# A change to a kernel

A Trainium2 kernel in Tile. Each change is traced through the code before it is run; then its result is given, and at the end why.

## The inputs

From the reference program:

~~~python
kernel_name = 'mk_hybrid_d1_jaxref_r8_e87bd2'
~~~

The reference program's inputs, by name, type and shape:

~~~text
L0_attn_a_hidden_state: float32 [1, 1024, 512]
L0_attn_a_wq: float32 [512, 512]
L0_attn_a_bq: float32 [512]
L0_attn_a_wk: float32 [512, 128]
L0_attn_a_bk: float32 [128]
L0_attn_a_wv: float32 [512, 128]
L0_attn_a_bv: float32 [128]
L0_attn_a_wo: float32 [512, 512]
L0_attn_a_bo: float32 [512]
L0_attn_b_scales_q: float32 [4, 4096]
L0_attn_b_scales_k: float32 [4, 1024]
L0_attn_b_scales_v: float32 [4, 1024]
L0_attn_b_scales_o: float32 [32, 512]
L0_attn_b_qw_q: int32 [512, 4096]
L0_attn_b_qw_k: int32 [512, 1024]
L0_attn_b_qw_v: int32 [512, 1024]
L0_attn_b_qw_o: int32 [4096, 512]
L0_ffn_W_base: float32 [512, 512]
L0_ffn_b_base: float32 [512]
L0_ffn_W_router: float32 [8, 512]
L0_ffn_A: float32 [8, 16, 512]
L0_ffn_B: float32 [8, 512, 16]
~~~

## The kernel

This version passes the check below. Parts that the changes do not touch are left out, as marked.

~~~python
from contextlib import ExitStack
import numpy as np
import concourse.bass as bass
import concourse.tile as tile
from concourse import mybir
from concourse.bass import ts
from concourse.masks import make_identity
from concourse._compat import with_exitstack
F32 = mybir.dt.float32
F32R = mybir.dt.float32r
BF16 = mybir.dt.bfloat16
I32 = mybir.dt.int32
# ... lines 13 to 15 left out
PSUM = bass.MemoryType.PSUM
P = 128
S = 1024
C = 512
NC_ = C // P
NT = S // P
EPS = 1e-5
BIG = 3.0e38
G = 8
J = 4
DA = 16
DB = 128
ZERO = 8.0
E = 8
R = 16
# ... lines 31 to 59 left out
):
    nc = tc.nc
    def pool(stack, name, bufs=1, space=None):
        kw = {} if space is None else {"space": space}
        return stack.enter_context(tc.tile_pool(name=name, bufs=bufs, **kw))
    const = pool(ctx, "const")
    x_v = x.rearrange("(a p h) c -> p a h c", p=P, h=2)
    out_v = out.rearrange("(a p h) c -> p a h c", p=P, h=2)
    x_sb = const.tile([P, 4, 2, C], F32, name="x_sb")
    for a in range(4):
        nc.sync.dma_start(x_sb[:, a], x_v[:, a])
    ident = const.tile([P, P], F32, name="ident")
    make_identity(nc, ident)
    eps_t = const.tile([P, 1], F32, name="eps_t")
# ... lines 74 to 76 left out
    nc.gpsimd.affine_select(
# ... lines 78 to 80 left out
        fill=-BIG,
        base=0,
# ... lines 83 to 85 left out
    ident_bf = const.tile([P, P], BF16, name="ident_bf")
    nc.gpsimd.tensor_copy(ident_bf, ident)
    ident_r = const.tile([P, P], F32R, name="ident_r")
    nc.gpsimd.tensor_copy(ident_r, ident)
    causal_bf = const.tile([P, P], BF16, name="causal_bf")
    nc.gpsimd.tensor_copy(causal_bf, causal)
    order = const.tile([P, 1, E], F32, name="order")
# ... lines 93 to 110 stand in the diff
        turn[0] += 1
        if turn[0] % 2:
# ... lines 113 to 165 stand in the diff
            big = pool(ph, "a_big")
            wq_in = wp.tile([P, NC_, C], F32, name="wq_in")
            wq_n = wp.tile([P, NC_, NC_, P], F32, name="wq_n")
            wk_n = wp.tile([P, NC_, G * DA], F32, name="wk_n")
            wv_n = wp.tile([P, NC_, G * DA], F32, name="wv_n")
            wo_n = wp.tile([P, NC_, C], F32, name="wo_n")
            nc.sync.dma_start(wk_n, wk.rearrange("(c p) o -> p c o", p=P))
            nc.sync.dma_start(wq_in, wq.rearrange("(c p) o -> p c o", p=P))
            nc.sync.dma_start(wv_n, wv.rearrange("(c p) o -> p c o", p=P))
            by_head = wq_in.rearrange("p k (j x) -> p k j x", j=J)
            for c in range(NC_):
                dst = wq_n[:, c].rearrange("p k (j x) -> p k j x", j=J)
                (nc.scalar.copy if c < 2 else nc.gpsimd.tensor_copy)(dst, by_head[:, :, :, ts(c, 32)])
            bq_sb = wp.tile([P, NC_], F32, name="bq_sb")
# ... lines 180 to 183 left out
            bv_b = wp.tile([P, G * DA], F32, name="bv_b")
            nc.gpsimd.dma_start(bv_b, bv.partition_broadcast(P))
            bo_b = wp.tile([P, 1, C], F32, name="bo_b")
            nc.gpsimd.dma_start(bo_b[:, 0, :], bo.partition_broadcast(P))
            NS = 3
            ks = [big.tile([P, S], F32R, name=f"ks{i}") for i in range(NS)]
            qs = [big.tile([P, 2, S], F32R, name=f"qs{i}") for i in range(NS)]
            ms_q = [big.tile([P, 2, S], F32R, name=f"ms_q{i}") for i in range(2)]
            ones = big.tile([P, P], F32R, name="ones")
            nc.gpsimd.memset(ones.bitcast(F32), 0.0)
            for r in (0, 64):
                nc.gpsimd.memset(ones[r : r + 2].bitcast(F32), 1.0)
            for i in range(2):
                nc.gpsimd.memset(ms_q[i].bitcast(F32), 0.0)
# ... lines 198 to 204 stand in the diff
            st_ps = pool(ph, "a_st_ps", 4, PSUM)
            av_ps = pool(ph, "a_av_ps", 1, PSUM)
            def split(hl, tok, w, bias, between=lambda: None):
                pp = st_ps.tile([P, C], F32, tag="st", name="pp")
                for c in range(NC_):
                    nc.tensor.matmul(pp, w(c), xT[:, c, tok], start=(c == 0), stop=(c == NC_ - 1))
                    between()
                nc.scalar.activation(hl[:, 0, tok], pp, AF.Identity, bias=bias)
                nc.vector.scalar_tensor_tensor(
                    hl[:, 1, tok], pp, bias, hl[:, 0, tok].bitcast(F32), ALU.add, ALU.subtract
                )
            k_hl = big.tile([P, 2, S], F32R, name="k_hl")
            q_hls = {}
            def queries(c, half, *between):
                if half == 0:
                    q_hls[c] = work.tile([P, 2, S], F32R, tag="q_hl", name="q_hl")
                split(q_hls[c], ts(half, C), lambda k: wq_n[:, c, k], bq_sb[:, c : c + 1], *between)
# ... lines 222 to 237 left out
            def values(t):
                pv = st_ps.tile([P, C], F32, tag="st", name="pv")
                for c in range(NC_):
                    nc.tensor.matmul(
                        pv[:, : G * DA],
                        xT[:, c, ts(t, P)],
                        wv_n[:, c, :],
                        start=(c == 0),
                        stop=(c == NC_ - 1),
                    )
                nc.vector.tensor_tensor(
                    v_sb[:, t, :, :DA],
                    pv[:, : G * DA].rearrange("p (g d) -> p g d", d=DA),
                    bv_b.rearrange("p (g d) -> p g d", d=DA),
                    ALU.add,
                )
            PAIRS = G * J // 2
            ms, large, o_sbs = {}, {}, {}
            def half_score(i, rows):
                pair, jj, t, half = i // 32, i // 16 % 2, i // 2 % 8, i % 2
# ... lines 258 to 268 left out
                at = 16 * half + 8 * jj + t
# ... lines 270 to 281 left out
                    mp = st_ps.tile([P, C], F32, tag="st", name="mp")
# ... lines 283 to 293 left out
            def exponentials(pair, kt, u, rows):
                if u == 0:
                    pTs[pair, kt] = work.tile([P, 4, C], F32, tag="pT", name="pT", bufs=3)
                st = st_ps.tile([P, C], F32, tag="st", name="st")
# ... lines 298 to 336 left out
            def tail(pair, oT):
# ... lines 338 to 340 left out
                pt = st_ps.tile([P, 4, P], F32, tag="st", name="pt")
                for i in range(4):
                    nc.tensor.transpose(pt[:, i, :], oT[:, ts(i, P)], ident)
                by = pt.rearrange("p t (j h e) -> p h t j e", j=2, h=2)
# ... lines 345 to 355 left out
            def project_out(a, h):
                py = st_ps.tile([P, C], F32, tag="st", name="py")
                for c in range(NC_):
                    nc.tensor.matmul(
                        py,
                        o_sbs[a][:, 4 * h + c, :],
                        wo_n[:, c, :],
                        start=(c == 0),
                        stop=(c == NC_ - 1),
                    )
                nc.vector.tensor_tensor(x_sb[:, a, h, :], x_sb[:, a, h, :], py, ALU.add)
            for half in range(2):
                split(k_hl, ts(half, C), lambda k: wk_n[:, k, :], bk_sb)
            for half in range(2):
                queries(0, half)
            stack_keys(0, nc.gpsimd)
            for pair in range(2):
# ... lines 373 to 378 stand in the diff
                    x_sb[:, a], x_sb[:, a], bo_b.to_broadcast([P, 2, C]), ALU.add
                )
            LEAD = 40
            n_score = 0
            low, high = slice(0, 64), slice(64, 128)
            def next_score(rows):
                nonlocal n_score
                n_score += 1
                if n_score <= 32 * PAIRS:
                    yield from half_score(n_score - 1, rows)
            def scores(n):
                for _ in range(n // 2):
                    side_by_side(next_score(low), next_score(high))
            with tc.manual_schedule(engines={mybir.EngineType.PE}):
                for t in range(NT):
                    values(t)
                scores(4)
                for half in range(2):
# ... lines 397 to 401 left out
                for pair in range(PAIRS):
                    for kt in range(NT):
                        side_by_side(
# ... lines 405 to 411 left out
                            chain(*[exponentials(pair, kt, u, high) for u in (0, 1, 3)]),
# ... lines 413 to 418 left out
                        if kt == 3:
                            for item in tails:
                                tail(*item)
                            tails.clear()
                        if kt in (5, 7) and pair % 4 == 0 and pair:
                            project_out(pair // 4 - 1, (kt - 5) // 2)
                        if kt == 7 and pair + NS < PAIRS:
                            if (pair + NS) % 2 == 0:
                                stack_keys((pair + NS) // 2, nc.sync)
                            stack_queries(pair + NS)
# ... lines 429 to 476 stand in the diff
                nc.vector.tensor_reduce(f, eq, AX.X, ALU.max)
                nc.vector.tensor_tensor(hot, eq, f.to_broadcast(wide), ALU.is_equal)
                return m, hot
            m1, hot1 = top(lg, 1)
            rest, gone = small("rest"), small("gone")
            nc.vector.tensor_scalar(rest, hot1, -1.0, 1.0, ALU.mult, ALU.add)
            nc.vector.tensor_tensor(rest, rest, lg, ALU.mult)
            nc.vector.tensor_scalar_mul(gone, hot1, -BIG)
            nc.vector.tensor_tensor(rest, rest, gone, ALU.add)
            m2, hot2 = top(rest, 2)
            ex, p1, p2 = small("ex", 1), small("p1", 1), small("p2", 1)
            nc.vector.tensor_tensor(ex, m2, m1, ALU.subtract)
            nc.scalar.activation(ex, ex, AF.Exp)
            nc.vector.tensor_scalar_add(p1, ex, 1.0)
            nc.vector.reciprocal(p1, p1)
            nc.vector.tensor_scalar_mul(p1, p1, 2.0)
# ... lines 493 to 528 stand in the diff
            sc_ps = pool(ph, "b_sc_ps", 1, PSUM)
            ac_ps = pool(ph, "b_ac_ps", 5, PSUM)
            v_sb = one.tile([P, NT, G * DB], F32, name="v_sb")
# ... lines 532 to 540 stand in the diff
                dst = r if len(rows.shape) == 2 else r.rearrange("p (c o) -> p c o", o=rows.shape[2])
                nc.sync.dma_start(dst, rows)
                nc.gpsimd.tensor_scalar_add(w, r, -ZERO)
                return w
            def input_weights(kind, qw, n):
                rows = qw[:, ts(n, DB)].rearrange("(c p) o -> p c o", p=P)
                return whole_numbers(kind, rows, NC_ * DB).rearrange("p (c o) -> p c o", o=DB)
            wks = {0: input_weights("k", qwk, 0)}
            wqs = {0: input_weights("q", qwq, 0)}
            wvs = {0: input_weights("k", qwv, 0)}
# ... lines 551 to 554 left out
            q_sc = one.tile([P, NC_, G * J], F32, name="q_sc")
            k_sc = one.tile([P, NC_, G], F32, name="k_sc")
# ... lines 557 to 562 left out
            so_n = s_n[: G * J, C:]
# ... lines 564 to 567 left out
            def scales():
                tp = ac_ps.tile([P, C], F32, tag="acc", name="tp")
                nc.tensor.transpose(tp[:, :P], sq_n, ident)
                nc.scalar.copy(q_sc, tp[:, :P].rearrange("p (c n) -> p c n", c=NC_))
                for rows, dst in ((sk_n, k_sc), (sv_n, v_sc)):
                    tp = ac_ps.tile([P, C], F32, tag="acc", name="tp")
                    nc.tensor.transpose(tp[:, : NC_ * G], rows, ident[: NC_ * G, : NC_ * G])
                    nc.scalar.copy(dst, tp[:, : NC_ * G].rearrange("p (c n) -> p c n", c=NC_))
                tp = ac_ps.tile([P, C], F32, tag="acc", name="tp")
                for c in range(NC_):
                    nc.tensor.transpose(
# ... lines 579 to 592 stand in the diff
                done = next(item[2], None)
                if done is None:
                    lane.remove(item)
                    return 0
                item[1] -= done
                return done
            credit = {id(short): 0, id(long): 0}
            def fill(lane, ns):
                credit[id(lane)] += ns
                while lane and credit[id(lane)] > 0:
                    credit[id(lane)] -= advance(lane, lane[0])
                if not lane:
                    credit[id(lane)] = 0
            def drain():
                while short or long:
                    fill(short, 4 * FAST)
                    fill(long, SLOW)
            def complete(name):
                for lane in (short, long):
                    for item in [q for q in lane if q[0] == name]:
                        while item in lane:
                            advance(lane, item)
            def left(lane):
                return sum(item[1] for item in lane)
# ... lines 617 to 623 stand in the diff
                    pp = ac_ps.tile([P, C], F32, tag="acc", name="pp")
                    exact(pp, w[:, c], x_hl[:, 0, c, tok], x_hl[:, 1, c, tok])
                    if c == 0:
                        nc.scalar.activation(acc, pp, AF.Copy, scale=scale(c))
# ... lines 628 to 635 stand in the diff
                    turned = work.tile([P, C], F32, tag="turned", name="turned")
                    nc.sync.dma_start(turned[0:64], acc[64:128])
                    nc.sync.dma_start(turned[64:128], acc[0:64])
                    eng.tensor_tensor(dst[:, tok], acc, cos_sb[:, tok], ALU.mult)
                    eng.tensor_tensor(turned, turned, sin_sb[:, tok], ALU.mult)
                    eng.tensor_tensor(dst[:, tok], dst[:, tok], turned, ALU.add)
                    yield 0
            def keys(g):
                kTs[g] = work.tile([P, S], F32, tag="kT", name=f"kT_{g}")
# ... lines 645 to 651 stand in the diff
                for half in range(2):
                    yield from scaled(vT[:, ts(half, C)], w, lambda c: v_sc[:, c, g : g + 1], half)
                long.append([("v", g), 4 * FAST, turned_values(g, vT)])
            def turned_values(g, vT):
                for half in range(2):
                    tp = ac_ps.tile([P, 4, P], F32, tag="acc", name="tp")
                    for i in range(4):
                        nc.tensor.transpose(tp[:, i, :], vT[:, ts(4 * half + i, P)], ident)
                    nc.scalar.copy(v_sb[:, ts(half, 4), ts(g, DB)], tp)
                    yield 2 * FAST
# ... lines 662 to 668 stand in the diff
                    nc.tensor.matmul(
# ... lines 670 to 684 stand in the diff
            place = {
                0: xT[:, 0, : 4 * P],
                2: xT[:, 0:2].rearrange("p c o -> p (c o)")[:, 4 * P : 16 * P],
                3: xT[:, 2:4].rearrange("p c o -> p (c o)"),
                1: one.tile([P, 8 * P], F32, name="pT_1"),
            }
            place = {k: v.rearrange("p (k o) -> p k o", o=2 * P) for k, v in place.items()}
            def transposed(n, t, p, k0):
                pT = place[t // 2]
                k1 = min(k0 + 4, t + 1)
                tp = ac_ps.tile([P, 4, P], F32, tag="acc", name="tp")
                for k in range(k0, k1):
                    nc.tensor.transpose(tp[:, k - k0, :].bitcast(F32R), p[:, ts(k, P)], ident_r)
                nc.scalar.copy(pT[:, k0:k1, ts(t % 2, P)], tp[:, : k1 - k0, :])
            def context(n, which):
                g = n // J
                pc = ac_ps.tile([P, C], F32, tag="acc", name="pc")
                for i, pair in enumerate(SETS[which]):
                    for k in range(2 * pair + 2):
                        lo = P if k == 2 * pair + 1 else 0
                        nc.tensor.matmul(
                            pc[:, 2 * P * i + lo : 2 * P * (i + 1)],
                            v_sb[:, k, ts(g, DB)],
                            place[pair][:, k, lo:],
                            start=(k == 0),
                            stop=(k == 2 * pair + 1),
                        )
                        if k % 2:
# ... lines 713 to 719 stand in the diff
                short.append([("o", n, which), 8 * FAST, project_out(n, which)])
            HALVES = 4
            def project_out(n, which):
                hl = halves[n, which]
                first, second = SETS[which]
                for c in range(NC_):
                    if c == NC_ - 1:
                        del halves[n, which]
                    py = ac_ps.tile([P, C], F32, tag="acc", name="py")
                    exact(py, wos[n][:, ts(c, P)], hl[:, 0], hl[:, 1])
                    y = yT[:, c].rearrange("p (i o) -> p i o", o=2 * P)
                    y = y[:, first : second + 1 : second - first]
                    py = py.rearrange("p (i o) -> p i o", o=2 * P)
                    scale = o_sc[:, c, n : n + 1]
                    if n == 0:
                        nc.scalar.activation(y, py, AF.Copy, scale=scale)
                    else:
                        nc.vector.scalar_tensor_tensor(y, py, scale, y, ALU.mult, ALU.add)
                    yield 2 * FAST
            HEADS = G * J
            LAG = 3
            LATER = 16 * FAST, 36 * P * SLOW // C
# ... lines 742 to 754 stand in the diff
                    which = int(t // 2 in SETS[1])
                    if part == 0:
                        complete(("c", n - 1, which))
                    if part == 0 or t >= 4:
                        transposed(n, t, p, 4 * part)
                    if part:
                        lagging.pop(0)
                        seen[n, which] = seen.get((n, which), 0) + 1
                        if seen[n, which] == 4:
                            complete(("v", n // J))
                            cost = 18 * P * SLOW // C
                            long.append([("c", n, which), cost, context(n, which)])
                for n in range(HEADS):
                    g, j = n // J, n % J
                    if n + 1 < HEADS:
# ... lines 770 to 776 stand in the diff
                        wvs[g + 1] = input_weights("k", qwv, g + 1)
                        short.append([("v", g + 1), 16 * FAST, values(g + 1)])
                    shares = [
# ... lines 780 to 790 stand in the diff
                            behind(1)
                        fill(long, shares[1])
                    complete(("q", n + 1))
                    if j == J - 1:
                        complete(("k", g + 1))
                while lagging:
                    behind(0)
                    fill(short, shares[0])
                    behind(1)
# ... lines 800 to 821 stand in the diff
    )
    freqs = np.arange(S, dtype=np.float32)[:, None] * inv.astype(np.float32)
    emb = np.concatenate([freqs, freqs], axis=-1).astype(np.float32).T
    share = float(DB) ** -0.25
# ... lines 826 to 829 left out
def kernel(**inputs):
    import concourse.bacc as _bacc
    import concourse.tile as _tile
    from concourse import mybir as _mybir
    from concourse.bass_utils import run_bass_kernel_spmd as _run
# ... lines 835 to 866 left out
    for name, v in given.items():
        v = np.ascontiguousarray(v)
        arrays[f"in_{name}_dram"] = v
        args.append(
            nc.dram_tensor(f"in_{name}_dram", v.shape, _mybir.dt.from_np(v.dtype), kind="ExternalInput").ap()
        )
    args.append(nc.dram_tensor("out_0_dram", (S, C), F32, kind="ExternalOutput").ap())
# ... lines 874 to 877 left out
~~~

## The check

Each version is built for the chip and then run in the instruction-level simulator with its race detector on. The run must end, and the outputs must be finite and agree with the reference within bounds. A version can fail by a data race, a semaphore race, a deadlock, NaN or inf, wrong values, a read of memory that it has not written, or a refusal by the build. The simulator fills memory that was never written with NaN and refuses most reads of bytes that still belong to an earlier tile. Tile gives a tile its slot at its first write; tiles of one tag take their slots in the order in which the code first writes them, while other ready work may be reordered; a deadlock over slots is found when the kernel is built.

## Change 1, to the kernel above

~~~diff
--- before.py
+++ after.py
@@ -93,18 +93,20 @@
     for e in range(E):
         nc.gpsimd.memset(order[:, :, e : e + 1], float(E - e))
     xT = const.tile([P, NC_, S], F32, name="xT")
+    shared = const.tile([P, NC_ * S], F32, name="shared")
+    AR = E * R + E
     fw = {}
-    def ffn_weights(stack):
-        sb = pool(stack, "fw")
-        fw["base"] = sb.tile([P, NC_, C], F32, name="w_base_sb")
-        fw["ar"] = sb.tile([P, NC_, E * R + E], F32, name="w_ar_sb")
-        fw["b"] = sb.tile([P, C], F32, name="w_b_sb")
-        fw["bias"] = sb.tile([P, 1, C], F32, name="b_base_sb")
+    def place_ffn_weights(room):
+        at = 0
+        for name, n, width in ("base", NC_, C), ("ar", NC_, AR), ("b", 1, C), ("bias", 1, C):
+            fw[name] = room[:, at : at + n * width].rearrange("p (c o) -> p c o", o=width)
+            at += n * width
+        return room[:, :at]
     def load_ffn_weights():
         nc.sync.dma_start(fw["ar"][:, :, : E * R], w_a.rearrange("(c p) o -> p c o", p=P))
         nc.sync.dma_start(fw["ar"][:, :, E * R :], w_router.rearrange("(c p) o -> p c o", p=P))
         nc.sync.dma_start(fw["base"], w_base.rearrange("(c p) o -> p c o", p=P))
-        nc.sync.dma_start(fw["b"], w_b)
+        nc.sync.dma_start(fw["b"][:, 0, :], w_b)
         nc.gpsimd.dma_start(fw["bias"][:, 0, :], b_base.partition_broadcast(P))
     turn = [0]
     def evacuate(dst, src):
@@ -113,53 +115,54 @@
             nc.scalar.copy(dst, src)
         else:
             nc.vector.tensor_copy(dst, src)
-    def layernorm_transposed(name, natural):
-        with ExitStack() as ph:
-            sb = pool(ph, f"ln_sb_{name}", 3)
-            ps = pool(ph, f"ln_ps_{name}", 4, PSUM)
-            mv = sb.tile([P, NT, 2], F32, name="mv", bufs=1)
-            rstd = sb.tile([P, NT], F32, name="rstd", bufs=1)
-            shift = sb.tile([P, NT], F32, name="shift", bufs=1)
-            for t in range(NT):
-                st = sb.tile([P, 6], F32, name="st")
-                nc.vector.bn_stats(st, x_sb[:, t // 2, t % 2, :])
-                nc.vector.bn_aggr(mv[:, t, :], st)
-                if t % 4 == 3:
-                    some = ts(t // 4, 4)
-                    nc.scalar.activation(rstd[:, some], mv[:, some, 1], AF.Sqrt, bias=eps_t)
-                    nc.vector.reciprocal(rstd[:, some], rstd[:, some])
-                    nc.vector.scalar_tensor_tensor(
-                        shift[:, some], mv[:, some, 0], -1.0, rstd[:, some], ALU.mult, ALU.mult
-                    )
-            for a in range(4):
-                xn = sb.tile([P, 2, C], F32, name="xn")
-                t = 2 * a
-                nc.vector.tensor_scalar(
-                    xn[:, 0, :],
-                    x_sb[:, a, 0, :],
-                    mv[:, t, 0:1],
-                    rstd[:, t : t + 1],
-                    ALU.subtract,
-                    ALU.mult,
+    class Norm:
+        def __init__(self):
+            self.st = const.tile([P, NT, 6], F32, name="st")
+            self.mv = const.tile([P, NT, 2], F32, name="mv")
+            self.rstd = const.tile([P, NT], F32, name="rstd")
+            self.shift = const.tile([P, NT], F32, name="shift")
+        def stats(self, a):
+            for t in (2 * a, 2 * a + 1):
+                nc.vector.bn_stats(self.st[:, t], x_sb[:, t // 2, t % 2, :])
+                nc.vector.bn_aggr(self.mv[:, t, :], self.st[:, t])
+        def scale(self, a0, a1):
+            some = slice(2 * a0, 2 * a1)
+            nc.scalar.activation(self.rstd[:, some], self.mv[:, some, 1], AF.Sqrt, bias=eps_t)
+            nc.vector.reciprocal(self.rstd[:, some], self.rstd[:, some])
+            nc.vector.scalar_tensor_tensor(
+                self.shift[:, some], self.mv[:, some, 0], -1.0, self.rstd[:, some], ALU.mult, ALU.mult
+            )
+        def rows(self, a, xn):
+            t = 2 * a
+            nc.vector.tensor_scalar(
+                xn[:, 0, :],
+                x_sb[:, a, 0, :],
+                self.mv[:, t, 0:1],
+                self.rstd[:, t : t + 1],
+                ALU.subtract,
+                ALU.mult,
+            )
+            nc.scalar.activation(
+                xn[:, 1, :],
+                x_sb[:, a, 1, :],
+                AF.Identity,
+                bias=self.shift[:, t + 1 : t + 2],
+                scale=self.rstd[:, t + 1 : t + 2],
+            )
+        def turned(self, a, xn, bank, natural, store):
+            for cp in range(NC_ // 2):
+                tp = bank()
+                by = tp.rearrange("q (c h p) -> q c h p", c=2, h=2)
+                for c in range(2):
+                    for h in range(2):
+                        nc.tensor.transpose(by[:, c, h, :], xn[:, h, ts(2 * cp + c, P)], ident)
+                order = "q c (p h) -> q c h p" if natural else "q c (h p) -> q c h p"
+                store(
+                    lambda dst: dst[:, 2 * cp : 2 * cp + 2, ts(a, 2 * P)].rearrange(order, h=2), by
                 )
-                nc.scalar.activation(
-                    xn[:, 1, :],
-                    x_sb[:, a, 1, :],
-                    AF.Identity,
-                    bias=shift[:, t + 1 : t + 2],
-                    scale=rstd[:, t + 1 : t + 2],
-                )
-                for cp in range(NC_ // 2):
-                    tp = ps.tile([P, 2, 2, P], F32, name="tp")
-                    for c in range(2):
-                        for h in range(2):
-                            nc.tensor.transpose(tp[:, c, h, :], xn[:, h, ts(2 * cp + c, P)], ident)
-                    dst = xT[:, 2 * cp : 2 * cp + 2, ts(a, 2 * P)]
-                    if natural:
-                        dst = dst.rearrange("q c (p h) -> q c h p", h=2)
-                    else:
-                        dst = dst.rearrange("q c (h p) -> q c h p", h=2)
-                    evacuate(dst, tp)
+    def to_xT(place, tp):
+        evacuate(place(xT), tp)
+    norm = Norm()
     def attention_a():
         with ExitStack() as ph:
             wp = pool(ph, "a_w")
@@ -198,7 +201,17 @@
             largest = [big.tile([P, P], F32R, name=f"largest{i}") for i in range(2)]
             for m in largest:
                 nc.gpsimd.memset(m.bitcast(F32), 0.0)
-            layernorm_transposed("a", True)
+            with ExitStack() as ln:
+                sb = pool(ln, "ln_sb", 3)
+                ps = pool(ln, "ln_ps", 4, PSUM)
+                for half in range(2):
+                    for a in (2 * half, 2 * half + 1):
+                        norm.stats(a)
+                    norm.scale(2 * half, 2 * half + 2)
+                for a in range(4):
+                    xn = sb.tile([P, 2, C], F32, name="xn")
+                    norm.rows(a, xn)
+                    norm.turned(a, xn, lambda: ps.tile([P, C], F32, name="tp"), True, to_xT)
             nc.sync.dma_start(wo_n, wo.rearrange("(c p) o -> p c o", p=P))
             work = pool(ph, "a_work", 2)
             sc_ps = pool(ph, "a_sc_ps", 3, PSUM)
@@ -373,6 +386,7 @@
                 stack_queries(pair)
             stack_keys(1, nc.gpsimd)
             stack_queries(2)
+            place_ffn_weights(shared)
             load_ffn_weights()
             for a in range(4):
                 nc.gpsimd.tensor_tensor(
@@ -429,48 +443,57 @@
                         if kt in (1, 3) and pair in (3, 7):
                             queries(pair // 4 + 2, kt // 2)
                 weighted(*behind)
+                for a in range(3):
+                    norm.stats(a)
+                norm.scale(0, 3)
                 for item in tails:
                     tail(*item)
-                for h in range(2):
-                    project_out(3, h)
-    def ffn(name, last):
-        layernorm_transposed(f"f{name}", False)
-        with ExitStack() as ph:
-            sb = pool(ph, f"f_sb_{name}", 1)
-            h_ps = pool(ph, f"f_h_ps_{name}", 2, PSUM)
-            t_ps = pool(ph, f"f_t_ps_{name}", 2, PSUM)
-            y_ps = pool(ph, f"f_y_ps_{name}", 3, PSUM)
-            for a in range(4):
-                nc.gpsimd.tensor_tensor(
-                    x_sb[:, a], x_sb[:, a], fw["bias"].to_broadcast([P, 2, C]), ALU.add
+                for a in range(3):
+                    xn = wq_in[:, 2 * (a % 2) : 2 * (a % 2) + 2]
+                    norm.rows(a, xn)
+                    norm.turned(
+                        a, xn, lambda: st_ps.tile([P, C], F32, tag="st", name="tp"), False, to_xT
+                    )
+                    if a:
+                        project_out(3, a - 1)
+    class Experts:
+        def __init__(self, name, sb, bank):
+            self.name, self.sb, self.bank, self.ys = name, sb, bank, {}
+            self.hl = sb.tile([P, NT, E * R + E], F32, name="hl")
+            self.hw = sb.tile([P, NT, E, R], F32, name="hw")
+            self.hwT = sb.tile([P, S], F32, name="hwT")
+        def bias(self, a):
+            nc.gpsimd.tensor_tensor(
+                x_sb[:, a], x_sb[:, a], fw["bias"].to_broadcast([P, 2, C]), ALU.add
+            )
+        def hidden(self, t):
+            ph = self.bank()
+            for c in range(NC_):
+                nc.tensor.matmul(
+                    ph[:, :AR],
+                    xT[:, c, ts(t, P)],
+                    fw["ar"][:, c, :],
+                    start=(c == 0),
+                    stop=(c == NC_ - 1),
                 )
-            hl = sb.tile([P, NT, E * R + E], F32, name="hl")
-            for t in range(NT):
-                ph_ = h_ps.tile([P, E * R + E], F32, name="ph")
-                for c in range(NC_):
-                    nc.tensor.matmul(
-                        ph_,
-                        xT[:, c, ts(t, P)],
-                        fw["ar"][:, c, :],
-                        start=(c == 0),
-                        stop=(c == NC_ - 1),
-                    )
-                evacuate(hl[:, t, :], ph_)
-            def base(t):
-                py = y_ps.tile([P, C], F32, name="py")
-                for c in range(NC_):
-                    nc.tensor.matmul(
-                        py, xT[:, c, ts(t, P)], fw["base"][:, c, :], start=(c == 0), stop=False
-                    )
-                return py
-            ys = {t: base(t) for t in range(2)}
-            def small(n, width=E):
-                return sb.tile([P, NT, width], F32, name=n)
-            lg = hl[:, :, E * R :]
-            wide = [P, NT, E]
+            evacuate(self.hl[:, t, :], ph[:, :AR])
+        def base(self, t):
+            py = self.ys[t] = self.bank()
+            for c in range(NC_):
+                nc.tensor.matmul(
+                    py, xT[:, c, ts(t, P)], fw["base"][:, c, :], start=(c == 0), stop=False
+                )
+        def route(self, t0, t1):
+            n = t1 - t0
+            def small(what, width=E):
+                return self.sb.tile([P, n, width], F32, name=f"{what}_{t0}")
+            some = slice(t0, t1)
+            lg = self.hl[:, some, E * R :]
+            wide = [P, n, E]
             ords = order.to_broadcast(wide)
-            def top(logits, n):
-                m, eq, f, hot = small(f"m{n}", 1), small(f"eq{n}"), small(f"f{n}", 1), small(f"hot{n}")
+            def top(logits, i):
+                m, eq = small(f"m{i}", 1), small(f"eq{i}")
+                f, hot = small(f"f{i}", 1), small(f"hot{i}")
                 nc.vector.tensor_reduce(m, logits, AX.X, ALU.max)
                 nc.vector.tensor_tensor(eq, logits, m.to_broadcast(wide), ALU.is_ge)
                 nc.vector.tensor_tensor(eq, eq, ords, ALU.mult)
@@ -493,36 +516,27 @@
             nc.vector.tensor_tensor(p2, p1, ex, ALU.mult)
             nc.vector.tensor_tensor(hot1, hot1, p1.to_broadcast(wide), ALU.mult)
             nc.vector.tensor_tensor(hot2, hot2, p2.to_broadcast(wide), ALU.mult)
-            wgt = sb.tile([P, NT, E, 1], F32, name="wgt")
+            wgt = self.sb.tile([P, n, E, 1], F32, name=f"wgt_{t0}")
             nc.vector.tensor_tensor(wgt[:, :, :, 0], hot1, hot2, ALU.add)
-            hw = sb.tile([P, NT, E, R], F32, name="hw")
             nc.vector.tensor_tensor(
-                hw,
-                hl[:, :, : E * R].rearrange("p t (e r) -> p t e r", r=R),
-                wgt.to_broadcast([P, NT, E, R]),
+                self.hw[:, some],
+                self.hl[:, some, : E * R].rearrange("p t (e r) -> p t e r", r=R),
+                wgt.to_broadcast([P, n, E, R]),
                 ALU.mult,
             )
-            hwT = sb.tile([P, S], F32, name="hwT")
-            for half in range(2):
-                tp = t_ps.tile([P, C], F32, name="tp")
-                for i in range(4):
-                    nc.tensor.transpose(
-                        tp[:, ts(i, P)],
-                        hw[:, 4 * half + i].rearrange("p e r -> p (e r)"),
-                        ident,
-                    )
-                evacuate(hwT[:, ts(half, C)], tp)
-            for t in range(NT):
-                py = ys.pop(t)
-                nc.tensor.matmul(py, hwT[:, ts(t, P)], fw["b"], start=False, stop=True)
-                if t + 2 < NT:
-                    ys[t + 2] = base(t + 2)
-                a, h = t // 2, t % 2
-                nc.vector.tensor_tensor(x_sb[:, a, h, :], x_sb[:, a, h, :], py, ALU.add)
-                if last and h:
-                    nc.sync.dma_start(out_v[:, a], x_sb[:, a])
+        def turned(self, t0, t1):
+            tp = self.bank()
+            for t in range(t0, t1):
+                nc.tensor.transpose(
+                    tp[:, ts(t - t0, P)], self.hw[:, t].rearrange("p e r -> p (e r)"), ident
+                )
+            evacuate(self.hwT[:, t0 * P : t1 * P], tp[:, : (t1 - t0) * P])
+        def finish(self, t):
+            py = self.ys.pop(t)
+            nc.tensor.matmul(py, self.hwT[:, ts(t, P)], fw["b"][:, 0, :], start=False, stop=True)
+            a, h = t // 2, t % 2
+            nc.vector.tensor_tensor(x_sb[:, a, h, :], x_sb[:, a, h, :], py, ALU.add)
     def attention_b():
-        layernorm_transposed("b", True)
         with ExitStack() as ph:
             one = pool(ph, "b_one")
             work = pool(ph, "b_work", 2)
@@ -532,9 +546,14 @@
             x_hl = one.tile([P, 2, NC_, S], F32R, name="x_hl")
             cos_sb = one.tile([P, S], F32, name="cos_sb")
             sin_sb = one.tile([P, S], F32, name="sin_sb")
-            yT = one.tile([P, NC_, S], F32, name="yT")
-            x_kept = pool(ph, "b_dram", space=bass.MemoryType.DRAM).tile([P, 4, 2, C], F32, name="x_kept")
-            nc.sync.dma_start(x_kept, x_sb)
+            yT = shared.rearrange("p (c s) -> p c s", c=NC_)
+            outside = pool(ph, "b_dram", space=bass.MemoryType.DRAM)
+            x_kept = outside.tile([P, 4, 2, C], F32, name="x_kept")
+            weights = place_ffn_weights(shared)
+            w_kept = outside.tile(list(weights.shape), F32, name="w_kept")
+            nc.sync.dma_start(w_kept, weights)
+            def bank():
+                return ac_ps.tile([P, C], F32, tag="acc", name="bank")
             def whole_numbers(kind, rows, n, bufs=2):
                 r = work.tile([P, n], I32, tag=f"r{kind}", name="r")
                 w = work.tile([P, n], F32R, tag=f"w{kind}", name="w", bufs=bufs)
@@ -579,14 +598,12 @@
                         tp[:, ts(c, G * J)], so_n[:, ts(c, P)], ident[: G * J, : G * J]
                     )
                 nc.scalar.copy(o_sc, tp[:, : NC_ * G * J].rearrange("p (c n) -> p c n", c=NC_))
-            for half in range(2):
-                for cp in range(2):
-                    some = (ts(cp, 2), ts(half, C))
-                    high = x_hl[:, 0][:, *some]
-                    nc.scalar.copy(high, xT[:, *some])
-                    nc.vector.tensor_tensor(
-                        x_hl[:, 1][:, *some], xT[:, *some], high.bitcast(F32), ALU.subtract
-                    )
+            def halves_of_x(a, xn):
+                def store(place, tp):
+                    high = place(x_hl[:, 0])
+                    nc.scalar.copy(high, tp)
+                    nc.vector.tensor_tensor(place(x_hl[:, 1]), tp, high.bitcast(F32), ALU.subtract)
+                norm.turned(a, xn, bank, True, store)
             short, long = [], []
             FAST, SLOW = 230, 858
             def advance(lane, item):
@@ -617,7 +634,7 @@
             def exact(ps, lhsT, high, low):
                 nc.tensor.matmul(ps, lhsT, high, start=True, stop=False)
                 nc.tensor.matmul(ps, lhsT, low, start=False, stop=True)
-            kTs, qTs, halves, issued = {}, {}, {}, []
+            kTs, qTs, halves, issued, late = {}, {}, {}, [], []
             def scaled(acc, w, scale, half):
                 tok = ts(half, C)
                 for c in range(NC_):
@@ -628,8 +645,8 @@
                     else:
                         nc.vector.scalar_tensor_tensor(acc, pp, scale(c), acc, ALU.mult, ALU.add)
                     yield 2 * FAST
-            def rotated(dst, w, scale, eng=nc.gpsimd):
-                for half in range(2):
+            def rotated(dst, w, scale, engines=(nc.gpsimd, nc.gpsimd)):
+                for half, eng in enumerate(engines):
                     tok = ts(half, C)
                     acc = work.tile([P, C], F32, tag="acc", name="acc")
                     yield from scaled(acc, w, scale, half)
@@ -645,7 +662,8 @@
                 yield from rotated(kTs[g], wks.pop(g), lambda c: k_sc[:, c, g : g + 1])
             def queries(n):
                 qTs[n] = work.tile([P, S], F32, tag="qT", name=f"qT_{n}")
-                yield from rotated(qTs[n], wqs.pop(n), lambda c: q_sc[:, c, n : n + 1], nc.gpsimd if n else nc.vector)
+                engines = 2 * (nc.gpsimd if n else nc.vector,)
+                yield from rotated(qTs[n], wqs.pop(n), lambda c: q_sc[:, c, n : n + 1], engines)
             def values(g):
                 vT = one.tile([P, S], F32, tag="vT", name=f"vT_{g}")
                 w = wvs.pop(g)
@@ -662,7 +680,7 @@
             def probabilities(n, t):
                 qT, kT = qTs[n], kTs[n // J]
                 keys = (t + 1) * P
-                wide = t >= NT // 2
+                wide = t >= NT // 2 or (n == 0 and t == 1)
                 sc = sc_ps.tile([P, S if wide else C], F32, tag=f"sc{wide}", name="sc")
                 for k0 in range(0, keys, C):
                     k1 = min(k0 + C, keys)
@@ -670,15 +688,15 @@
                         sc[:, k0:k1], qT[:, ts(t, P)], kT[:, k0:k1], start=True, stop=(k1 < keys)
                     )
                 nc.tensor.matmul(sc[:, ts(t, P)], ident_bf, causal_bf, start=False, stop=True)
-                m = work.tile([P, 1], F32, tag="m", name="m", bufs=4)
+                m = work.tile([P, 1], F32, tag="m", name="m", bufs=3)
                 nc.vector.tensor_reduce(m, sc[:, :keys], AX.X, ALU.max, negate=True)
                 p = x_sb[:, len(issued) % 4].rearrange("p h c -> p (h c)")
                 issued.append(t)
-                total = work.tile([P, 1], F32, tag="total", name="total", bufs=4)
+                total = work.tile([P, 1], F32, tag="total", name="total", bufs=3)
                 nc.scalar.activation(p[:, :keys], sc[:, :keys], AF.Exp, bias=m, accum_out=total)
                 nc.vector.reciprocal(total, total)
                 nc.vector.tensor_scalar_mul(p[:, :keys], p[:, :keys], total)
-                moved = work.tile([P, S if wide else C], F32R, tag=f"moved{wide}", name="moved")
+                moved = late[0].tile([P, S if wide else C], F32R, tag=f"moved{wide}", name="moved")
                 nc.sync.dma_start(moved[:, :keys].bitcast(F32), p[:, :keys])
                 return moved
             SETS = (0, 3), (1, 2)
@@ -713,7 +731,7 @@
                             yield (4 * P - lo) * SLOW // C
                 if len(halves) == HALVES:
                     complete(("o", *min(halves)))
-                hl = work.tile([P, 2, C], F32R, tag="ctx", name=f"ctx_{n}", bufs=HALVES)
+                hl = late[0].tile([P, 2, C], F32R, tag="ctx", name=f"ctx_{n}", bufs=HALVES)
                 nc.scalar.copy(hl[:, 0], pc)
                 nc.vector.tensor_tensor(hl[:, 1], pc, hl[:, 0].bitcast(F32), ALU.subtract)
                 halves[n, which] = hl
@@ -742,13 +760,63 @@
             KEPT = 8 * FAST, 9 * P * SLOW // C
             TURNS = [0, 6, 1, 7, 2, 4, 3, 5]
             with tc.manual_schedule(engines={mybir.EngineType.PE}):
-                scales()
-                short += [[("k", 0), 16 * FAST, keys(0)], [("q", 0), 16 * FAST, queries(0)]]
-                for item in 2 * short:
-                    while advance(short, item):
-                        pass
-                short.append([("v", 0), 16 * FAST, values(0)])
-                fill(short, 2500)
+                with ExitStack() as fs:
+                    sb = pool(fs, "f1_sb")
+                    moe = Experts("1", sb, bank)
+                    xns = [sb.tile([P, 2, C], F32, name=f"xn{i}") for i in range(2)]
+                    def ready(a):
+                        nc.sync.dma_start(x_kept[:, a], x_sb[:, a])
+                        norm.stats(a)
+                        norm.scale(a, a + 1)
+                        norm.rows(a, xns[a % 2])
+                    norm.stats(3)
+                    norm.scale(3, 4)
+                    norm.rows(3, xns[0])
+                    for a in range(4):
+                        moe.bias(a)
+                    for t in range(6):
+                        moe.hidden(t)
+                    norm.turned(3, xns[0], bank, False, to_xT)
+                    for t in (6, 7):
+                        moe.hidden(t)
+                    moe.route(0, 6)
+                    moe.route(6, 8)
+                    moe.base(0)
+                    moe.base(1)
+                    moe.turned(0, 4)
+                    moe.finish(0)
+                    moe.base(2)
+                    moe.finish(1)
+                    ready(0)
+                    moe.turned(4, 8)
+                    moe.base(3)
+                    scales()
+                    moe.finish(2)
+                    moe.base(4)
+                    moe.finish(3)
+                    halves_of_x(0, xns[0])
+                    ready(1)
+                    moe.base(5)
+                    moe.finish(4)
+                    moe.base(6)
+                    moe.finish(5)
+                    halves_of_x(1, xns[1])
+                    ready(2)
+                    short += [[("k", 0), 16 * FAST, keys(0)], [("q", 0), 16 * FAST, queries(0)]]
+                    moe.base(7)
+                    for item in list(short):
+                        while advance(short, item):
+                            pass
+                    moe.finish(6)
+                    moe.finish(7)
+                    ready(3)
+                    halves_of_x(2, xns[0])
+                    short.append([("v", 0), 16 * FAST, values(0)])
+                    for _ in range(4):
+                        advance(short, short[-1])
+                    halves_of_x(3, xns[1])
+                last = ExitStack()
+                late.append(pool(last, "b_late", 2))
                 lagging, seen = [], {}
                 def behind(part):
                     n, t, p = lagging[0]
@@ -770,7 +838,7 @@
                         wqs[n + 1] = input_weights("q", qwq, n + 1)
                         wos[n + 1] = whole_numbers("o", qwo[ts(n + 1, P), :], C)
                         short.insert(0, [("q", n + 1), 16 * FAST, queries(n + 1)])
-                    if j == 1 and g + 1 < G:
+                    if j == 1 and 0 < g < G - 1:
                         wks[g + 1] = input_weights("k", qwk, g + 1)
                         short.append([("k", g + 1), 16 * FAST, keys(g + 1)])
                     if j == 2 and g + 1 < G:
@@ -780,11 +848,14 @@
                         (left(lane) + LATER[i] - KEPT[i]) // NT if n else left(lane) // 5
                         for i, lane in enumerate((short, long))
                     ]
-                    for t in TURNS if n else range(NT):
-                        if t == NT // 2 and n == 0:
+                    for t in TURNS if n else [0, 1, 2, 4, 3, 5, 6, 7]:
+                        lagging.append((n, t, probabilities(n, t)))
+                        if n == t == 0:
                             complete(("k", 0))
                             complete(("q", 0))
-                        lagging.append((n, t, probabilities(n, t)))
+                            wks[1] = input_weights("k", qwk, 1)
+                            short.append([("k", 1), 16 * FAST, keys(1)])
+                            shares[0] = left(short) // NT
                         fill(short, shares[0])
                         if len(lagging) > LAG:
                             behind(0)
@@ -800,22 +871,52 @@
                     fill(long, shares[1])
                 nc.sync.dma_start(x_sb, x_kept)
                 drain()
+                late.pop()
+                last.close()
+                sb = pool(ph, "f2_sb")
+                moe = Experts("2", sb, bank)
+                xns = [sb.tile([P, 2, C], F32, name=f"xn{i}") for i in range(2)]
+                weights = place_ffn_weights(x_hl.rearrange("p i c s -> p (i c s)").bitcast(F32))
+                nc.sync.dma_start(weights, w_kept)
+                def back(a):
+                    for h in range(2):
+                        py = bank()
+                        for c in range(NC_):
+                            y = yT[:, c, ts(a, 2 * P)].rearrange("q (p h) -> q h p", h=2)
+                            nc.tensor.transpose(py[:, ts(c, P)], y[:, h], ident)
+                        nc.vector.tensor_tensor(x_sb[:, a, h, :], x_sb[:, a, h, :], py, ALU.add)
+                    norm.stats(a)
+                    norm.scale(a, a + 1)
+                    norm.rows(a, xns[a % 2])
+                    moe.bias(a)
+                def turned(a):
+                    norm.turned(a, xns[a % 2], bank, False, to_xT)
+                    for t in (2 * a, 2 * a + 1):
+                        moe.hidden(t)
+                back(0)
+                back(1)
+                turned(0)
+                back(2)
+                moe.base(0)
+                turned(1)
+                back(3)
+                moe.route(0, 4)
+                moe.base(1)
+                turned(2)
+                turned(3)
+                moe.route(4, 8)
+                moe.base(2)
+                moe.turned(0, 4)
                 for t in range(NT):
-                    a, h = t // 2, t % 2
-                    py = ac_ps.tile([P, C], F32, tag="acc", name="py")
-                    for c in range(NC_):
-                        y = yT[:, c, ts(a, 2 * P)].rearrange("q (p h) -> q h p", h=2)
-                        nc.tensor.transpose(py[:, ts(c, P)], y[:, h], ident)
-                    nc.vector.tensor_tensor(x_sb[:, a, h, :], x_sb[:, a, h, :], py, ALU.add)
-    with ExitStack() as ph:
-        ffn_weights(ph)
-        attention_a()
-        ffn("1", False)
+                    moe.finish(t)
+                    if t + 3 < NT:
+                        moe.base(t + 3)
+                    if t == 2:
+                        moe.turned(4, 8)
+                    if t % 2:
+                        nc.sync.dma_start(out_v[:, t // 2], x_sb[:, t // 2])
+    attention_a()
     attention_b()
-    with ExitStack() as ph:
-        ffn_weights(ph)
-        load_ffn_weights()
-        ffn("2", True)
 def _rope_tables():
     inv = np.float32(1.0) / np.float32(10000.0) ** (
         np.arange(0, DB, 2, dtype=np.float32) / np.float32(DB)
~~~

### Trace

1. The hunks, in diff order.
   - `shared` ([P, 4096] F32) replaces the `fw` pool, and `place_ffn_weights` carves views from it.
   - `Norm` replaces `layernorm_transposed`; its `st`, `mv`, `rstd`, `shift` live in `const`.
   - Attention A runs its norm inline, then at its end norms a=0..2 through `wq_in` and `st_ps`.
   - `Experts` splits the feed-forward block into methods that take PSUM from `bank`.
   - Attention B puts `yT` in `shared`, adds `w_kept` in DRAM, and fills `x_hl` in `halves_of_x`.
   - `rotated` takes two engines; `wide` includes (n=0, t=1); `m` and `total` go to 3 buffers; `moved` and `ctx` move to `b_late`.
   - The first feed-forward runs inside B before the heads; keys(1) starts earlier; the first head's order changes.
   - The second feed-forward runs at the end of B, with weights reloaded into `x_hl`.

2. Do the weight views fit, and are they fully written? Widths are 4*512 + 4*136 + 512 + 512 = 3616, under 4096. The loads write `ar` in two parts (0:128, 128:136), `base`, `b` and `bias`, so every byte of `weights` is written before `dma_start(w_kept, weights)`. In the second round 3616 fits the 2*4*1024 = 8192 words of `x_hl`, and `dma_start(weights, w_kept)` fills the same layout. Covered.

3. Does `yT` in `shared` overwrite weights in use? `yT` is first written by `project_out` with n=0, which follows the whole first feed-forward and the `w_kept` copy in code. Both are views of one tile, so Tile orders the write behind those reads. The later `place_ffn_weights(x_hl...)` points `fw` away before `Experts("2")` reads it, leaving `yT` to `back`.

4. Attention A's tail. `project_out(pair // 4 - 1, ...)` at pairs 4, 8, 12 finishes a=0,1,2, so `norm.stats(a)` for a<3 reads finished rows. `wq_in` slices are [P,2,C]: 0:2, 2:4, 0:2; the reuse at a=2 waits on the transposes of a=0. `wq_in` was read only by the early copies into `wq_n`. `norm.turned` overwrites `xT` after all `queries` and `values`. `project_out(3, a - 1)` runs for h=0 and h=1, so a=3 is complete before B's `norm.stats(3)`.

5. Layout. `by` is (c h p) in a [P,512] bank, 2 KiB, one bank. With natural False, the column is a*256 + h*128 + p, which is token row t=2a+h, as `hidden(t)` and `finish(t)` use. With natural True, (p h) matches the rows of `x_v`. The lambda in `store` is called at once, so `cp` is current.

6. First feed-forward, banks (`ac_ps` has 5; `sc_ps` holds 2+1, total 8). `hidden` 0..5 reads xT columns 0..767, written in A. `turned(3)` writes 768..1023 before `hidden(6)` and `hidden(7)`. Live `ys`: {0,1} plus one for `moe.turned(0, 4)`; then finish 0, base 2, and so on, never more than two or three, ending with {6,7}. Transient banks free after evacuation. `hwT` columns 0..511 precede `finish(0..3)`, 512..1023 precede `finish(4)`. No slot cycle is visible.

7. `xns` and residual. `ready(0)` writes `xns[0]` after `turned(3, xns[0])`; `ready(2)` follows `halves_of_x(0)`; `ready(3)` follows `halves_of_x(1)`. `ready(a)` comes after finishes 2a and 2a+1: 0,1; 2,3; 4,5; 6,7. `norm.rows(3)` precedes `bias(3)`. `x_kept` thus gets all four rows with bias and result included.

8. Does keys(0) read `x_hl` not yet written? At the loop `for item in list(short)`, only a=0,1 (tokens 0..511) have been stored. `scaled` half 0 reads `ts(0, 512)`. The question is whether `while advance(short, item)` goes on into half 1. `rotated` ends each half with `yield 0`, and `advance` returns `done`, here 0, so the loop stops after half 0. keys, then queries, stay in `short`. values(0) gets four `advance` calls, the four c steps of half 0. `halves_of_x(2)` and `(3)` are both issued before any later fill. So half 1 reads written data.

9. First head. t=0 needs kT and qT columns 0..127, from half 0. Right after it, `complete(("k", 0))` and `complete(("q", 0))` finish half 1, before t=4 needs 640 keys. `wks[1]` is the third tile of tag wk (2 buffers): its predecessor k0 was just finished by that `complete`. kT_1 takes the kT slot that kT_0 does not hold; kT_2 comes at j==1 with g=1, after head group 0's scores. `0 < g < G - 1` gives k2..k7.

10. `moved` slots: two per width. The order 0,1,2,4,3,5,6,7 has widths N W N W N W W W. With LAG 3, t=6 is the third W behind 4 and 5; its copy waits for the transposes of t=4, emitted next by `behind`. The scores of t=6 do not read that copy, so the PE reaches those transposes. The fill between them could need `acc` slots whose `turned` copies use the same sync queue, but the copies may be scheduled first when ready. `x_sb` slots rotate by four. `m` and `total` at three buffers are freed inside each `probabilities`. t=1 in a wide tile reads only 256 written columns.

11. `b_late`: created after `fs` closes and before the first `probabilities`; `late[0]` is read by `context` through `drain()`, and `late.pop()` follows. Sizes: `moved` 8192 + 4096, `ctx` 16384, 28672 bytes. The `f1_sb` and `f2_sb` tiles are 4352 + 4096 + 4096 + 8192 plus small ones, below that.

12. Space elsewhere: B swaps 16384 for `yT` and gains about 320 bytes of norm state, less the trimmed buffers. A gains 1920 plus 320 bytes over the `fw` pool. Several tiles are in left-out lines, so no total can be formed.

13. Second feed-forward. `back(2)` refills `xns[0]` after `turned(0)`, `back(3)` refills `xns[1]` after `turned(1)`. `route(0, 4)` follows hidden 0..3. Live banks: base 0,1,2 plus `moe.turned`, four of five. `finish(t)` then `base(t + 3)` reaches 7; `turned(4, 8)` at t=2 precedes `finish(4)`. Output goes out after odd t. `xT` writes wait on `context` reads of `place`.

14. Engines: GpSimd touches only SBUF in `bias`; the Trainium skill's PSUM page bars it from PSUM, and the PSUM reads in `halves_of_x` are ScalarE and VectorE, with one PSUM input each. The F32 matmul views of `x_hl` are bitcast back.

15. Forecast: a pass. The riskiest new access is half-finished `x_hl` in keys(0), closed by `yield 0` stopping `while advance(short, item)`. What remains is unseen space in A and B, then the slot order of `moved`.

Verdict before the run: it passes the check (chance of passing: 77 in 100).

### Result

The version passed the check. It also gave the right result on a Trainium2 chip.

## Why change 1 passed

A near version read memory that it had not written, or went out of bounds:

~~~text
RuntimeError: Attempt to read data for sbuf tensor shared_91 (id: 15) accessed memory that's uninitialized
~~~

From that version to this one:

~~~diff
--- before.py
+++ after.py
@@ -97,10 +97,16 @@
     AR = E * R + E
     fw = {}
-    def load_ffn_weights(room):
+    def place_ffn_weights(room):
         at = 0
         for name, n, width in ("base", NC_, C), ("ar", NC_, AR), ("b", 1, C), ("bias", 1, C):
             fw[name] = room[:, at : at + n * width].rearrange("p (c o) -> p c o", o=width)
             at += n * width
-        nc.sync.dma_start(fw["base"].rearrange("p c o -> p (c o)"), x_sb[:, 0:2].rearrange("p c j o -> p (c j o)"))
+        return room[:, :at]
+    def load_ffn_weights():
+        nc.sync.dma_start(fw["ar"][:, :, : E * R], w_a.rearrange("(c p) o -> p c o", p=P))
+        nc.sync.dma_start(fw["ar"][:, :, E * R :], w_router.rearrange("(c p) o -> p c o", p=P))
+        nc.sync.dma_start(fw["base"], w_base.rearrange("(c p) o -> p c o", p=P))
+        nc.sync.dma_start(fw["b"][:, 0, :], w_b)
+        nc.gpsimd.dma_start(fw["bias"][:, 0, :], b_base.partition_broadcast(P))
     turn = [0]
     def evacuate(dst, src):
@@ -381,5 +387,6 @@
             stack_keys(1, nc.gpsimd)
             stack_queries(2)
-            load_ffn_weights(shared)
+            place_ffn_weights(shared)
+            load_ffn_weights()
             for a in range(4):
                 nc.gpsimd.tensor_tensor(
@@ -541,5 +548,9 @@
             sin_sb = one.tile([P, S], F32, name="sin_sb")
             yT = shared.rearrange("p (c s) -> p c s", c=NC_)
-            x_kept = pool(ph, "b_dram", space=bass.MemoryType.DRAM).tile([P, 4, 2, C], F32, name="x_kept")
+            outside = pool(ph, "b_dram", space=bass.MemoryType.DRAM)
+            x_kept = outside.tile([P, 4, 2, C], F32, name="x_kept")
+            weights = place_ffn_weights(shared)
+            w_kept = outside.tile(list(weights.shape), F32, name="w_kept")
+            nc.sync.dma_start(w_kept, weights)
             def bank():
                 return ac_ps.tile([P, C], F32, tag="acc", name="bank")
@@ -866,5 +877,6 @@
                 moe = Experts("2", sb, bank)
                 xns = [sb.tile([P, 2, C], F32, name=f"xn{i}") for i in range(2)]
-                load_ffn_weights(x_hl.rearrange("p i c s -> p (i c s)").bitcast(F32))
+                weights = place_ffn_weights(x_hl.rearrange("p i c s -> p (i c s)").bitcast(F32))
+                nc.sync.dma_start(weights, w_kept)
                 def back(a):
                     for h in range(2):
~~~

The place where this change could most easily read unwritten bytes is `shared`: one tile that holds the feed-forward weights and later `yT`. The code decides it. `place_ffn_weights` cuts four views of 2048 + 544 + 512 + 512 = 3616 words from its 4096, and `load_ffn_weights` then fills all of them: `ar` in two parts (columns 0:128 and 128:136), `base`, `b` and `bias`. `nc.sync.dma_start(w_kept, weights)` copies exactly `room[:, :at]`, so it reads none of the 480 words left over. `yT` first lands through `project_out` with `n == 0`, an `activation` that writes without reading.

The near version's `load_ffn_weights(room)` held a single DMA, into `fw["base"]`, sourced from `x_sb`. Nothing wrote `ar`, `b` or `bias` in `shared`. Its run stopped with "sbuf tensor shared_91 ... accessed memory that's uninitialized". The message names the tensor but not the reader; likely it is `moe.bias`, which reads `fw["bias"]`, or `moe.hidden`, which reads `fw["ar"]`. The five loads, now issued after `place_ffn_weights(shared)`, write those bytes. For the second block, `nc.sync.dma_start(weights, w_kept)` refills the same layout inside `x_hl`.

The trace in hindsight. Step 2 decided it: the width sum and the list of loads cover what the near version left unwritten. Step 8 closed the half-filled `x_hl` through `yield 0`.

Step 6 is loose, not false, in "never more than two or three": it counts the live `ys` and the bank of `moe.turned(0, 4)` together. After `moe.base(5)`, `finish(4)`, `base(6)`, `finish(5)`, the live set is {6}, and at most two are live after any `base` from 0 to 7: {0,1}, {1,2}, {2,3}, {3,4}, {4,5}, {5,6}, {6,7}; before `finish(2)` it is {2,3}. So the peak of `ys` alone is two, and three with the bank of `moe.turned(0, 4)`.

Steps 10 and 12 left doubts: the `moved` order, and space whose tiles are partly left out. The pass settles both for the build and the simulator, and the chip run gave right values.

To carry over. When separate weight tiles become views carved from one shared tile, add the view widths and match every view that is read with a DMA that writes it before the first read, on each placement of the views.
